# A change to a kernel

A Trainium2 kernel in Tile for eight cores. Each change is traced through the code before it is run; then its result is given, and at the end why.

## The inputs

From the reference program:

~~~python
kernel_name = 'mk_conv_preact_d2_conv_nhwc96_bfefe8'
~~~

The reference program's inputs, by name, type and shape, before any split over the cores:

~~~text
x: bfloat16 [8, 64, 64, 96]
L0_conv_in_proj_w: bfloat16 [384, 96]
L0_conv_conv_w: bfloat16 [192, 1, 3, 3]
L0_conv_conv_b: bfloat16 [192]
L0_conv_x_proj_w: bfloat16 [4, 38, 192]
L0_conv_dt_proj_w: bfloat16 [4, 192, 6]
L0_conv_dt_proj_b: bfloat16 [4, 192]
L0_conv_A_logs: bfloat16 [768, 16]
L0_conv_Ds: bfloat16 [768]
L0_conv_ln_g: bfloat16 [192]
L0_conv_ln_b: bfloat16 [192]
L0_conv_out_proj_w: bfloat16 [96, 192]
L1_conv_W1: bfloat16 [384, 96]
L1_conv_b1: bfloat16 [384]
L1_conv_W2: bfloat16 [96, 384]
L1_conv_b2: bfloat16 [96]
L1_conv_coef: bfloat16 [384, 3]
~~~

## The kernel

This version passes the check below. Parts that the changes do not touch are left out, as marked.

~~~python
import numpy as np
import ml_dtypes
import concourse.bass as bass
from concourse import mybir
from concourse.kernels.custom_comms.mesh import tile_mesh_allgather_device
BF = mybir.dt.bfloat16
F32 = mybir.dt.float32
A = mybir.AluOpType
AF = mybir.ActivationFunctionType
PSUM = bass.MemoryType.PSUM
def input_shard_spec():
    return {"x": (("core_a", "core_b", "hbm"), None, None, None)}
def _resample():
    n = 128
    r = np.ones(n)
    r[33:96] = 0.0
    up = np.zeros((n, 64))
    for j in range(64):
        z = np.zeros(n)
        z[2 * j] = 1.0
        up[:, j] = np.fft.ifft(np.fft.fft(z) * 2 * r).real
    r[32] = 0.5
# ... lines 23 to 28 left out
    return up, dn
def _consts():
    up, dn = _resample()
    c = np.zeros((128, 128 + 128 + 64 + 192 + 192), np.float32)
# ... lines 33 to 44 left out
    for i in range(96):
        for j in range(96):
            if i // 3 == j // 3:
                g[i, j] = 1.0 / 3.0
    return c.astype(ml_dtypes.bfloat16), g
def kernel(tc, ins, outs):
    nc = tc.nc
    V, S, G, T = nc.vector, nc.scalar, nc.gpsimd, nc.tensor
# ... lines 53 to 57 left out
    bc_d = nc.dram_tensor("bc_scratch", (4, 38, 4096), BF)
    HL = 2048
    def small(pool, src, shape, name, rearr=None, f32=True, eng=None):
        t = pool.tile(shape, BF, name=name + "_b")
        (eng or nc.sync).dma_start(out=t[:], in_=src)
        if not f32:
            return t
        t2 = pool.tile(shape, F32, name=name)
        G.tensor_copy(t2[:], t[:])
        return t2
    with tc.tile_pool(name="res", bufs=1) as res:
        wcm = tc.tile_pool(name="w", bufs=1)
        wp = wcm.__enter__()
        K = res.tile([128, 704], BF, name="K")
        nc.sync.dma_start(out=K[:], in_=cd[:, :])
        ident = K[:, 0:128]
        UT = K[:, 128:256]
        DT = K[:, 256:320]
        Cm = K[:, 320:512]
        Cr = K[:, 512:704]
        G96 = res.tile([96, 96], F32, name="G96")
        nc.sync.dma_start(out=G96[:], in_=gd[:, :])
        ones = res.tile([128, 128], BF, name="ones")
        V.memset(ones[:], 1.0)
        sz_m = res.tile([128, 4096], BF, name="sz_m")
        sz_r = res.tile([64, 4096], BF, name="sz_r")
        Ym = res.tile([128, 4096], BF, name="Ym")
        Yr = res.tile([128, 4096], BF, name="Yr")
        WoT_m = res.tile([128, 96], BF, name="WoT_m")
        WoT_r = res.tile([64, 96], BF, name="WoT_r")
        W1T = res.tile([96, 384], BF, name="W1T")
        W2T = res.tile([128, 3, 96], BF, name="W2T")
        W1n = res.tile([128, 3, 96], BF, name="W1n")
        xv = x.rearrange("b h w c -> (b h w) c")
        cb = wp.tile([128, 2], BF, name="cb_b")
        ln = wp.tile([128, 4], BF, name="ln_b")
        dtb_b = wp.tile([128, 6], BF, name="dtb_b")
        Dt_b = wp.tile([128, 6], BF, name="Dt_b")
        Al_b = wp.tile([128, 6, 16], BF, name="Al_b")
        cw_m = wp.tile([128, 9], BF, name="cw_m")
        cw_r = wp.tile([128, 9], BF, name="cw_r")
# ... lines 99 to 106 left out
        qi = [0]
        def ld(o, i):
            q[qi[0] % 2].dma_start(out=o, in_=i)
            qi[0] += 1
# ... lines 111 to 127 left out
        cbf = wp.tile([128, 2], F32, name="cbf")
        V.tensor_copy(cbf[:], cb[:])
        lnf = res.tile([128, 4], F32, name="lnf")
        V.tensor_copy(lnf[:], ln[:])
        dtb = wp.tile([128, 6], F32, name="dtb")
        V.tensor_copy(dtb[:], dtb_b[:])
        Dtf = wp.tile([128, 6], F32, name="Dtf")
        V.tensor_copy(Dtf[:], Dt_b[:])
        An = wp.tile([128, 96], F32, name="An")
        S.activation(An[:], Al_b[:].rearrange("p t n -> p (t n)"), AF.Exp)
        V.tensor_scalar(An[:], An[:], -1.0, None, A.mult)
        cwf_m = wp.tile([128, 9], F32, name="cwf_m")
        V.tensor_copy(cwf_m[:], cw_m[:])
        cwf_r = wp.tile([128, 9], F32, name="cwf_r")
        V.tensor_copy(cwf_r[:], cw_r[:])
        DD = wp.tile([128, 6, 128], BF, name="DD")
        for t in range(6):
            V.tensor_scalar(DD[:, t, :], ident, Dtf[:, t:t + 1], None, A.mult)
        Un = wp.tile([128, 4096], BF, name="Un")
        Uw = wp.tile([128, 4096], BF, name="Uw")
        Ux = wp.tile([128, 4096], BF, name="Ux")
        XPT_m = wp.tile([128, 4, 38], BF, name="XPT_m")
        XPT_r = wp.tile([128, 4, 38], BF, name="XPT_r")
        dtT = wp.tile([6, 4, 192], BF, name="dtT")
        Yx = wp.tile([128, 4096], BF, name="Yx")
        with tc.tile_pool(name="pro", bufs=1) as pp, tc.tile_pool(name="pro2", bufs=2) as pp2, \
                tc.tile_pool(name="psP", bufs=6, space=PSUM) as psP:
            def pst(shape, dt=F32):
                return psP.tile(shape, dt, tag="p", name="pst")
            x_sb = pp.tile([128, 32, 96], BF, name="x_sb")
            xT = pp.tile([96, 4096], BF, name="xT")
            nc.sync.dma_start(out=x_sb[:], in_=xv.rearrange("(j p) c -> p j c", p=128))
            win = pp.tile([128, 4, 96], BF, name="win")
            wi = ins["L0_conv_in_proj_w"]
            ld(win[:, 0, :], wi[0:128])
            ld(win[0:64, 1, :], wi[128:192])
            ld(win[64:128, 1, :], wi[128:192])
            ld(win[:, 2, :], wi[192:320])
            ld(win[0:64, 3, :], wi[320:384])
            xp = pp.tile([38, 4, 256], BF, name="xp")
            xpv = ins["L0_conv_x_proj_w"].rearrange("k c d -> c k d")
            ld(xp[:, :, 0:192], xpv)
            ld(xp[:, :, 192:256], xpv[:, :, 128:192])
            dw_m = pp.tile([128, 4, 6], BF, name="dw_m")
            dw_r = pp.tile([64, 4, 6], BF, name="dw_r")
            dwv = ins["L0_conv_dt_proj_w"].rearrange("k d r -> d k r")
            ld(dw_m[:], dwv[0:128])
            ld(dw_r[:], dwv[128:192])
            wo = pp.tile([96, 192], BF, name="wo")
            ld(wo[:], ins["L0_conv_out_proj_w"][:, :])
            ld(W1n[:], ins["L1_conv_W1"].rearrange("(j p) c -> p j c", p=128))
            w2 = pp.tile([96, 384], BF, name="w2")
            ld(w2[:], ins["L1_conv_W2"][:, :])
            for g in range(4):
                pt = pst([96, 1024], BF)
                for j in range(8):
                    T.transpose(pt[:, j * 128:(j + 1) * 128], x_sb[:, g * 8 + j, :], ident)
                V.tensor_copy(xT[:, g * 1024:(g + 1) * 1024], pt[:])
            st = pp.tile([96, 8, 6], F32, name="st")
            for g in range(8):
                V.bn_stats(st[:, g, :], xT[:, g * 512:(g + 1) * 512])
            mv = pp.tile([96, 2], F32, name="mv")
            V.bn_aggr(mv[:], st[:].rearrange("p a b -> p (a b)"))
            eps5 = wp.tile([128, 1], F32, name="eps5")
            V.memset(eps5[:], 1e-5)
            def group_stats(mv, pool, psget, nm):
                e2 = pool.tile([96, 2], F32, name=nm + "e2")
# ... lines 195 to 199 left out
                gm = pool.tile([96, 4], F32, name=nm + "gm")
# ... lines 201 to 205 left out
                rs = pool.tile([96, 1], F32, name=nm + "rs")
# ... lines 207 to 209 left out
            xn = pp.tile([96, 66, 66], BF, name="xn")
            V.memset(xn[:], 0.0)
            V.tensor_scalar(xn[:, 1:65, 1:65], xT[:].rearrange("p (h w) -> p h w", h=64), gm[:, 0:1], rs1[:, 0:1], A.subtract, A.mult)
            wt_nm = pp.tile([128, 9, 96], BF, name="wt_nm")
            wt_nr = pp.tile([128, 9, 96], BF, name="wt_nr")
# ... lines 215 to 217 left out
            wT_m = pp.tile([96, 9, 128], BF, name="wT_m")
            wT_r = pp.tile([96, 9, 128], BF, name="wT_r")
# ... lines 220 to 225 left out
            wzT = pp.tile([96, 192], BF, name="wzT")
            pt = pst([96, 192], BF)
            T.transpose(pt[:, 0:128], win[:, 2, :], ident)
            T.transpose(pt[:, 128:192], win[0:64, 3, :], ident[0:64, 0:64])
            V.tensor_copy(wzT[:], pt[:])
            V.memset(XPT_r[:], 0.0)
            for k in range(4):
                pt = pst([128, 2, 38], BF)
                T.transpose(pt[:, 0, :], xp[:, k, 0:128], ident[0:38, 0:38])
                T.transpose(pt[:, 1, :], xp[:, k, 128:256], ident[0:38, 0:38])
                V.tensor_copy(XPT_m[:, k, :], pt[:, 0, :])
                o = 64 * (k % 2)
                V.tensor_copy(XPT_r[o:o + 64, k, :], pt[o:o + 64, 1, :])
            pt = pst([6, 4, 192], BF)
            for k in range(4):
                T.transpose(pt[:, k, 0:128], dw_m[:, k, :], ident)
                T.transpose(pt[:, k, 128:192], dw_r[:, k, :], ident[0:64, 0:64])
            V.tensor_copy(dtT[:], pt[:])
            pt = pst([128, 2, 96], BF)
            T.transpose(pt[:, 0, :], wo[:, 0:128], ident[0:96, 0:96])
            T.transpose(pt[0:64, 1, :], wo[:, 128:192], ident[0:96, 0:96])
            V.tensor_copy(WoT_m[:], pt[:, 0, :])
            V.tensor_copy(WoT_r[:], pt[0:64, 1, :])
            pt = pst([96, 384], BF)
            for j in range(3):
                T.transpose(pt[:, j * 128:(j + 1) * 128], W1n[:, j, :], ident)
            V.tensor_copy(W1T[:], pt[:])
            pt = pst([128, 3, 96], BF)
            for j in range(3):
                T.transpose(pt[:, j, :], w2[:, j * 128:(j + 1) * 128], ident[0:96, 0:96])
            V.tensor_copy(W2T[:], pt[:])
            def nat8(ap, i):
                return ap.rearrange("p (t h w) -> p h w t", t=2, w=32)[:, 8 * i:8 * i + 8]
            for i in range(8):
# ... lines 260 to 279 left out
            for k in range(4):
                u = Un if k % 2 == 0 else Uw
                xd = pp2.tile([38, 4096], BF, tag="xd", name="xd")
                for i in range(8):
                    sl = slice(i * 512, (i + 1) * 512)
                    pc = pst([38, 512])
                    T.matmul(pc[:], lhsT=XPT_m[:, k, :], rhs=u[:, sl], start=True, stop=False)
                    T.matmul(pc[:], lhsT=XPT_r[:, k, :], rhs=Ux[:, sl], start=False, stop=True)
                    V.tensor_copy(xd[:, sl], pc[:])
                nc.sync.dma_start(out=bc_d[k], in_=xd[:])
        bcv = bc_d[:, :, :].rearrange("k r (t i) -> k r t i", t=2)
        HW2 = HL // 2
        def ym_w(t, w0, nw):
            return Ym[:].rearrange("p (u h t w) -> p t w u h", u=2, t=2, w=32)[:, t, w0 // 2:(w0 + nw) // 2]
        chunks = []
        for (t, k) in [(0, 0), (2, 2), (1, 1), (3, 3), (4, 0), (5, 2)]:
            back = k >= 2
            for ci, c in enumerate((1, 0) if back else (0, 1)):
                chunks.append(dict(t=t, k=k, back=back, c=c, ci=ci, mixed=t >= 4, U=Ux if t >= 4 else (Un if k % 2 == 0 else Uw)))
        zc = wp.tile([128, 1], BF, name="zc")
        V.memset(zc[:], 0.0)
        with tc.tile_pool(name="lp", bufs=2) as lp, tc.tile_pool(name="l3", bufs=3) as l3, \
                tc.tile_pool(name="l1", bufs=1) as l1, tc.tile_pool(name="l2", bufs=2) as l2, \
                tc.tile_pool(name="psA", bufs=2, space=PSUM) as psA, tc.tile_pool(name="psY", bufs=1, space=PSUM) as psY:
            def prep(q):
                t, k, c, mixed = q["t"], q["k"], q["c"], q["mixed"]
                f = 1 if q["back"] else 0
                cs = slice(c * HW2, (c + 1) * HW2)
                dts, cbs = [], []
                for j in range(2 if mixed else 1):
                    d_ = l1.tile([6, 2, HW2], BF, tag="dts%d" % j, name="dts")
                    nc.sync.dma_start(out=d_[:], in_=bcv[k + j, 0:6, :, cs])
                    dts.append(d_)
                    r_ = l1.tile([16, 2, HW2], BF, tag="bc%d" % j, name="bc")
                    for m in range(2):
                        nc.sync.dma_start(out=r_[:, m, :], in_=bcv[k + j, 6 + 16 * m:22 + 16 * m, f, cs])
                    G.tensor_tensor(r_[:, 0, :], r_[:, 0, :], r_[:, 1, :], A.mult)
                    cbs.append(r_[:, 0, :])
                dl = lp.tile([128, 2, HW2], F32, tag="dl", name="dl")
                du = lp.tile([128, 2, HW2], BF, tag="du", name="du")
                d2 = lp.tile([128, HW2], F32, tag="d2", name="d2")
                cbd = lp.tile([128, HW2], BF, tag="cbd", name="cbd")
                for p in range(2):
                    pd = psA.tile([128, HW2], F32, tag="S", name="pd")
                    for i in range(2):
                        sl = slice(i * 512, (i + 1) * 512)
                        if not mixed:
                            T.matmul(pd[:, sl], lhsT=dtT[:, k, 0:128], rhs=dts[0][:, p, sl], start=True, stop=True)
                        else:
                            for j in range(2):
                                T.matmul(pd[64 * j:64 * j + 64, sl], lhsT=dtT[:, k + j, 128:192], rhs=dts[j][:, p, sl], start=True, stop=True)
                    S.activation(dl[:, p, :], pd[:], AF.Softplus, bias=dtb[:, t:t + 1])
                Uv = q["U"][:].rearrange("p (t i) -> p t i", t=2)[:, :, cs]
                V.tensor_tensor(du[:], dl[:], Uv, A.mult)
                G.tensor_tensor(d2[:], dl[:, 0, :], dl[:, 1, :], A.add)
                pb = psA.tile([128, HW2], F32, tag="S", name="pcb")
                for i in range(2):
                    sl = slice(i * 512, (i + 1) * 512)
                    if not mixed:
                        T.matmul(pb[:, sl], lhsT=ones[0:16, :], rhs=cbs[0][:, sl], start=True, stop=True)
                    else:
                        for j in range(2):
                            T.matmul(pb[64 * j:64 * j + 64, sl], lhsT=ones[0:16, 0:64], rhs=cbs[j][:, sl], start=True, stop=True)
                V.tensor_tensor(cbd[:], du[:, f, :], pb[:], A.mult)
                q.update(dl=dl, du=du, d2=d2, cbd=cbd, Uv=Uv, f=f, cs=cs)
                if q["ci"] == 0:
                    q["hst"] = lp.tile([128, 16], BF, tag="hst", name="hst")
            def pre(st):
                q, n = st["q"], st["n"]
                t, k, f = q["t"], q["k"], q["f"]
                Bb = l3.tile([128, 2, HW2], BF, tag="Bb", name="Bb")
                Cb = l3.tile([128, 2, HW2], BF, tag="Cb", name="Cb")
                for (dst, r) in ((Bb, 6 + n), (Cb, 22 + n)):
                    nj = 2 if q["mixed"] else 1
                    w = 128 // nj
                    for j in range(nj):
                        nc.sync.dma_start(out=dst[w * j:w * j + w], in_=bcv[k + j, r:r + 1, :, q["cs"]].broadcast_to([w, 2, HW2]))
                sc = An[:, t * 16 + n:t * 16 + n + 1]
                a = l3.tile([128, 2, HW2], BF, tag="a", name="a")
                S.activation(a[:], q["dl"][:], AF.Exp, scale=sc)
                a2 = l2.tile([128, HW2], F32, tag="a2", name="a2")
                S.activation(a2[:], q["d2"][:], AF.Exp, scale=sc)
                st.update(Bb=Bb, Cb=Cb, a=a, a2=a2)
            def main(st):
                q, n = st["q"], st["n"]
                f = q["f"]
                s = 1 - f
                a, Bb, Cb, a2 = st["a"], st["Bb"], st["Cb"], st["a2"]
                b = l3.tile([128, 2, HW2], BF, tag="b", name="b")
                V.tensor_tensor(b[:], q["du"][:], Bb[:], A.mult)
                e = l2.tile([128, HW2], BF, tag="e", name="e")
                G.tensor_tensor(e[:], a[:, s, :], b[:, f, :], A.mult)
                ps = psA.tile([128, HW2], F32, tag="S", name="ps")
                for i in range(2):
                    sl = slice(i * 512, (i + 1) * 512)
                    T.matmul(ps[:, sl], lhsT=ident, rhs=b[:, s, sl], start=True, stop=False)
                    T.matmul(ps[:, sl], lhsT=ident, rhs=e[:, sl], start=False, stop=True)
                w = l2.tile([128, HW2], BF, tag="w", name="w")
                (G if n % 4 == 3 else V).tensor_tensor(w[:], a[:, f, :], Cb[:, f, :], A.mult)
                h = l3.tile([128, HW2 + 2], BF, tag="h", name="h")
                first = q["ci"] == 0
                hst = q["hst"][:, n:n + 1]
                carry = HW2 + 1 if q["back"] else 0
                S.copy(h[:, carry:carry + 1], zc[:] if first else hst)
                hm = h[:, 1:HW2 + 1]
                init = 0.0 if first else hst
                if not q["back"]:
                    V.tensor_tensor_scan(hm, a2[:], ps[:], init, A.mult, A.add)
                    hp = h[:, 0:HW2]
                    last = h[:, HW2:HW2 + 1]
                else:
                    V.tensor_tensor_scan(hm[:, ::-1], a2[:, ::-1], ps[:, ::-1], init, A.mult, A.add)
                    hp = h[:, 2:HW2 + 2]
                    last = h[:, 1:2]
                z = l3.tile([128, HW2], BF, tag="z", name="z")
                V.tensor_tensor(z[:], w[:], hp, A.mult)
                v = l3.tile([128, HW2], BF, tag="v", name="v")
                G.tensor_tensor(v[:], hm, Cb[:, s, :], A.mult)
                if first:
                    S.copy(hst, last)
                y = q["y"]
                for i in range(2):
                    sl = slice(i * 512, (i + 1) * 512)
                    T.matmul(y[:, f, sl], lhsT=ident, rhs=z[:, sl], start=(n == 0), stop=False)
                    T.matmul(y[:, s, sl], lhsT=ident, rhs=v[:, sl], start=(n == 0), stop=False)
            def finish(q):
                t, c, f, cs, y = q["t"], q["c"], q["f"], q["cs"], q["y"]
                w0 = c * 32
                for p in range(2):
                    for i in range(2):
                        sl = slice(i * 512, (i + 1) * 512)
                        gs = slice(c * HW2 + i * 512, c * HW2 + (i + 1) * 512)
                        acc = [(DD[:, t, :], q["Uv"][:, p, sl])]
                        if p == f:
                            acc.append((ident, q["cbd"][:, sl]))
                        if t == 2:
                            acc.append((ident, Ym[:].rearrange("p (t i) -> p t i", t=2)[:, p, gs]))
                        elif t in (1, 3):
                            acc.append((ident, ym_w(p, w0 + 16 * i, 16)))
                        elif t == 5:
                            acc.append((ident, Yx[:].rearrange("p (t i) -> p t i", t=2)[:, p, gs]))
                        for m, (l_, r_) in enumerate(acc):
                            T.matmul(y[:, p, sl], lhsT=l_, rhs=r_, start=False, stop=(m == len(acc) - 1))
                if t in (0, 2):
                    S.copy(Ym[:].rearrange("p (t i) -> p t i", t=2)[:, :, cs], y[:])
                elif t in (1, 3):
                    for p in range(2):
                        S.copy(ym_w(p, w0, 32), y[:, p, :].rearrange("p (w u h) -> p w u h", u=2, h=32))
                elif t == 4:
                    S.copy(Yx[:].rearrange("p (t i) -> p t i", t=2)[:, :, cs], y[:])
                else:
                    S.copy(Yr[0:64].rearrange("p (t i) -> p t i", t=2)[:, :, cs], y[0:64])
                    for p in range(2):
                        S.copy(Yr[64:128].rearrange("p (u h t w) -> p t w u h", u=2, t=2, w=32)[:, p, w0 // 2:w0 // 2 + 16],
                               y[64:128, p, :].rearrange("p (w u h) -> p w u h", u=2, h=32))
            steps = [dict(q=q, n=n, i=i) for i, q in enumerate(chunks) for n in range(16)]
            with tc.manual_schedule(engines={mybir.EngineType.Activation}):
                prep(chunks[0])
                LA = 2
                for st in steps[:LA]:
                    pre(st)
                for si, st in enumerate(steps):
                    if st["n"] == 0:
                        st["q"]["y"] = psY.tile([128, 2, HW2], F32, tag="y", name="y")
                    if st["n"] == 8 and st["i"] + 1 < len(chunks):
                        nq = chunks[st["i"] + 1]
                        if nq["ci"] == 1:
                            nq["hst"] = st["q"]["hst"]
                        prep(nq)
                    if si + LA < len(steps):
                        pre(steps[si + LA])
                    main(st)
                    if st["n"] == 15:
                        finish(st["q"])
        wcm.__exit__(None, None, None)
        with tc.tile_pool(name="t1", bufs=1) as tp, tc.tile_pool(name="t3", bufs=3) as t3:
            x1w = tp.tile([64, 96, 64], BF, name="x1w")
            x_w = tp.tile([64, 64, 96], BF, tag="xF", name="x_w")
            nc.scalar.dma_start(out=x_w[:], in_=x.rearrange("b h w c -> (b w) h c"))
            x_t = tp.tile([128, 32, 96], BF, tag="oT", name="x_t")
            nc.sync.dma_start(out=x_t[:], in_=xv.rearrange("(j p) c -> p j c", p=128))
            st2 = tp.tile([96, 8, 6], F32, name="st2")
            coef_b = tp.tile([128, 3, 3], BF, name="coef_b")
            nc.sync.dma_start(out=coef_b[:], in_=ins["L1_conv_coef"].rearrange("(j p) k -> p j k", p=128))
            coef = tp.tile([128, 3, 3], F32, name="coef")
            V.tensor_copy(coef[:], coef_b[:])
            b1_b = tp.tile([128, 3], BF, name="b1_b")
            nc.sync.dma_start(out=b1_b[:], in_=ins["L1_conv_b1"].rearrange("(j p) -> p j", p=128))
            b2bc = tp.tile([64, 96], BF, name="b2bc")
            nc.sync.dma_start(out=b2bc[:], in_=ins["L1_conv_b2"].rearrange("(o c) -> o c", o=1).broadcast_to([64, 96]))
            b1f = tp.tile([128, 3], F32, name="b1f")
            V.tensor_copy(b1f[:], b1_b[:])
            with tc.tile_pool(name="psT", bufs=2, space=PSUM) as psT:
                epsl = tp.tile([128, 1], F32, name="epsl")
                V.memset(epsl[:], 1e-5 * 192.0 * 192.0)
                def par(ap, i):
                    return ap.rearrange("p (t i) -> p t i", t=2)[:, :, i * 256:(i + 1) * 256]
                for i in range(8):
                    ym = psT.tile([128, 512], F32, tag="ym", name="ym")
                    yr = psT.tile([64, 512], F32, tag="yr", name="yr")
# ... lines 480 to 483 left out
                    qm = t3.tile([128, 512], BF, tag="qm", name="qm")
                    qr = t3.tile([64, 512], BF, tag="qr", name="qr")
                    S.activation(qm[:], ym[:], AF.Square)
                    S.activation(qr[:], yr[:], AF.Square)
                    vr = psT.tile([128, 512], F32, tag="vr", name="vr")
                    T.matmul(vr[:], lhsT=ones[:], rhs=qm[:], start=True, stop=False)
                    T.matmul(vr[:], lhsT=ones[0:64, :], rhs=qr[:], start=False, stop=True)
                    lv = t3.tile([128, 512], F32, tag="lv", name="lv")
                    S.activation(lv[:], vr[:], AF.Ln, scale=1.0 / 192.0, bias=epsl[:, 0:1])
                    rs = t3.tile([128, 512], F32, tag="rs", name="rs")
                    S.activation(rs[:], lv[:], AF.Exp, scale=-0.5)
                    tm = t3.tile([128, 512], BF, tag="tm", name="tm")
                    tr = t3.tile([64, 512], BF, tag="tr", name="tr")
# ... lines 497 to 500 left out
                    nm = t3.tile([128, 512], BF, tag="nm", name="nm")
                    V.tensor_tensor(nm[:].rearrange("p (h w t) -> p t h w", t=2, w=32), tm[:].rearrange("p (t h w) -> p t h w", t=2, w=32), par(sz_m[:], i).rearrange("p t (h w) -> p t h w", w=32), A.mult)
                    nr = t3.tile([64, 512], BF, tag="nr", name="nr")
                    V.tensor_tensor(nr[:].rearrange("p (h w t) -> p t h w", t=2, w=32), tr[:].rearrange("p (t h w) -> p t h w", t=2, w=32), par(sz_r[:], i).rearrange("p t (h w) -> p t h w", w=32), A.mult)
                    po = psT.tile([96, 512], F32, tag="vr", name="po")
# ... lines 506 to 510 left out
                    for hh in range(2):
                        px = psT.tile([64, 4, 96], F32, tag="px", name="px")
# ... lines 513 to 519 left out
                mv2 = tp.tile([96, 2], F32, name="mv2")
                V.bn_aggr(mv2[:], st2[:].rearrange("p a b -> p (a b)"))
                gm2, r2 = group_stats(mv2, tp, lambda s: psT.tile(s, F32, tag="px", name="pgs"), "g2")
                W1p = tp.tile([96, 384], BF, name="W1p")
                V.tensor_scalar(W1p[:], W1T[:], r2[:, 0:1], None, A.mult)
                mb = tp.tile([96, 1], BF, name="mb")
                V.tensor_copy(mb[:], gm2[:, 0:1])
                b1p = tp.tile([128, 3], F32, name="b1p")
                v0 = tp.tile([128, 3], F32, name="v0")
                pb = psT.tile([128, 3], F32, tag="px", name="pb")
# ... lines 530 to 534 left out
                vb = tp.tile([128, 3, 64], BF, name="vb")
                W2a = tp.tile([128, 3, 96], BF, name="W2a")
                W2b = tp.tile([128, 3, 96], BF, name="W2b")
# ... lines 538 to 541 left out
                pk = psT.tile([64, 96], F32, tag="ym", name="pk")
                for j in range(3):
                    T.matmul(pk[:], lhsT=vb[:, j, :], rhs=W2T[:, j, :], start=(j == 0), stop=(j == 2))
                kb = tp.tile([64, 96], F32, name="kb")
                V.tensor_tensor(kb[:], pk[:], b2bc[:], A.add)
                pq = psT.tile([96, 96], F32, tag="yr", name="pq")
                for j in range(3):
                    T.matmul(pq[:], lhsT=W1n[:, j, :], rhs=W2a[:, j, :], start=(j == 0), stop=(j == 2))
                GT = tp.tile([96, 96], BF, name="GT")
                V.tensor_scalar(GT[:], pq[:], r2[:, 0:1], None, A.mult)
            with tc.tile_pool(name="psU", bufs=4, space=PSUM) as psU:
                E = tp.tile([64, 128, 96], BF, tag="Eg", name="E")
                upX = tp.tile([96, 128, 128], BF, tag="big", name="upX")
                ev = [0]
                def evac(o, i):
                    if ev[0] % 2 == 0:
                        S.copy(o, i)
                    else:
                        V.tensor_copy(o, i)
                    ev[0] += 1
                for c4 in range(24):
                    pu = psU.tile([64, 4, 128], F32, tag="u", name="pu")
# ... lines 564 to 566 left out
                for w4 in range(32):
                    pu = psU.tile([96, 4, 128], F32, tag="u", name="pu")
# ... lines 569 to 571 left out
                x1k = tp.tile([64, 96, 64], BF, name="x1k")
                G.tensor_tensor(x1k[:], x1w[:], kb[:].unsqueeze(2).broadcast_to([64, 96, 64]), A.add)
            with tc.tile_pool(name="psV", bufs=6, space=PSUM) as psV, tc.tile_pool(name="psG", bufs=2, space=PSUM) as psG:
                g = tp.tile([128, 96, 128], BF, tag="Eg", name="g")
                for w4 in range(32):
                    sq = t3.tile([128, 3, 512], BF, tag="sq", name="sq")
                    ux = upX[:, w4 * 4:w4 * 4 + 4, :].rearrange("p w h -> p (w h)")
                    for j in range(3):
                        ph = psV.tile([128, 512], F32, tag="h", name="ph")
                        T.matmul(ph[:], lhsT=W1p[:, j * 128:(j + 1) * 128], rhs=ux, start=True, stop=True)
                        if j == 2:
                            hb = t3.tile([128, 512], BF, tag="hb", name="hb")
# ... lines 584 to 587 left out
                    pg = psG.tile([128, 4, 96], F32, tag="g", name="pg")
# ... lines 589 to 593 left out
            F = tp.tile([128, 96, 64], BF, tag="xF", name="F")
            oT = tp.tile([128, 32, 96], BF, tag="oT", name="oT")
            with tc.tile_pool(name="psD", bufs=4, space=PSUM) as psD:
                for c8 in range(12):
                    pf = psD.tile([128, 8, 64], F32, tag="f", name="pf")
# ... lines 599 to 601 left out
                for cg in range(6):
                    pf = psD.tile([128, 16, 32], F32, tag="f", name="pf")
# ... lines 604 to 609 left out
            every = tp.tile([128, 8, 3072], BF, tag="big", name="every")
# ... lines 611 to 616 left out
~~~

## The check

Each version is built for the chip and then run in the instruction-level simulator with its race detector on. The run must end, and the outputs must be finite and agree with the reference within bounds. A version can fail by a data race, a semaphore race, a deadlock, NaN or inf, wrong values, a read of memory that it has not written, or a refusal by the build. The simulator fills memory that was never written with NaN and refuses most reads of bytes that still belong to an earlier tile. Tile gives a tile its slot at its first write; tiles of one tag take their slots in the order in which the code first writes them, while other ready work may be reordered; a deadlock over slots is found when the kernel is built.

## Change 1, to the kernel above

~~~diff
--- before.py
+++ after.py
@@ -56,6 +56,7 @@
     x = ins["x"]
     out = outs[0]
     bc_d = nc.dram_tensor("bc_scratch", (4, 38, 4096), BF)
+    cb_d = nc.dram_tensor("cb_scratch", (4, 2048), BF)
     HL = 2048
     def small(pool, src, shape, name, rearr=None, f32=True, eng=None):
         t = pool.tile(shape, BF, name=name + "_b")
@@ -148,7 +149,7 @@
         Ux = wp.tile([128, 4096], BF, name="Ux")
         XPT_m = wp.tile([128, 4, 38], BF, name="XPT_m")
         XPT_r = wp.tile([128, 4, 38], BF, name="XPT_r")
-        dtT = wp.tile([6, 4, 192], BF, name="dtT")
+        dtT = wp.tile([12, 6, 128], BF, name="dtT")
         Yx = wp.tile([128, 4096], BF, name="Yx")
         with tc.tile_pool(name="pro", bufs=1) as pp, tc.tile_pool(name="pro2", bufs=2) as pp2, \
                 tc.tile_pool(name="psP", bufs=6, space=PSUM) as psP:
@@ -168,11 +169,13 @@
             xpv = ins["L0_conv_x_proj_w"].rearrange("k c d -> c k d")
             ld(xp[:, :, 0:192], xpv)
             ld(xp[:, :, 192:256], xpv[:, :, 128:192])
-            dw_m = pp.tile([128, 4, 6], BF, name="dw_m")
-            dw_r = pp.tile([64, 4, 6], BF, name="dw_r")
+            dw = pp.tile([128, 6, 12], BF, name="dw")
+            V.memset(dw[:], 0.0)
             dwv = ins["L0_conv_dt_proj_w"].rearrange("k d r -> d k r")
-            ld(dw_m[:], dwv[0:128])
-            ld(dw_r[:], dwv[128:192])
+            ld(dw[:, 0:4, 0:6], dwv[0:128])
+            for k in range(4):
+                o = k % 2
+                ld(dw[64 * o:64 * o + 64, 4 + k // 2, 6 * o:6 * o + 6], dwv[128:192, k, :])
             wo = pp.tile([96, 192], BF, name="wo")
             ld(wo[:], ins["L0_conv_out_proj_w"][:, :])
             ld(W1n[:], ins["L1_conv_W1"].rearrange("(j p) c -> p j c", p=128))
@@ -236,10 +239,9 @@
                 V.tensor_copy(XPT_m[:, k, :], pt[:, 0, :])
                 o = 64 * (k % 2)
                 V.tensor_copy(XPT_r[o:o + 64, k, :], pt[o:o + 64, 1, :])
-            pt = pst([6, 4, 192], BF)
-            for k in range(4):
-                T.transpose(pt[:, k, 0:128], dw_m[:, k, :], ident)
-                T.transpose(pt[:, k, 128:192], dw_r[:, k, :], ident[0:64, 0:64])
+            pt = pst([12, 6, 128], BF)
+            for k in range(6):
+                T.transpose(pt[:, k, :], dw[:, k, :], ident)
             V.tensor_copy(dtT[:], pt[:])
             pt = pst([128, 2, 96], BF)
             T.transpose(pt[:, 0, :], wo[:, 0:128], ident[0:96, 0:96])
@@ -287,6 +289,17 @@
                     T.matmul(pc[:], lhsT=XPT_r[:, k, :], rhs=Ux[:, sl], start=False, stop=True)
                     V.tensor_copy(xd[:, sl], pc[:])
                 nc.sync.dma_start(out=bc_d[k], in_=xd[:])
+                fk = k // 2
+                rr = pp2.tile([16, 2, 2048], BF, tag="rr", name="rr")
+                for m in range(2):
+                    nc.scalar.dma_start(out=rr[:, m, :], in_=bc_d[k, 6 + 16 * m:22 + 16 * m, fk * 2048:(fk + 1) * 2048])
+                G.tensor_tensor(rr[:, 0, :], rr[:, 0, :], rr[:, 1, :], A.mult)
+                cbr = pp2.tile([1, 2048], BF, tag="cbr", name="cbr")
+                for i in range(4):
+                    pc = pst([1, 512])
+                    T.matmul(pc[:], lhsT=ones[0:16, 0:1], rhs=rr[:, 0, i * 512:(i + 1) * 512], start=True, stop=True)
+                    V.tensor_copy(cbr[:, i * 512:(i + 1) * 512], pc[:])
+                nc.scalar.dma_start(out=cb_d[k:k + 1, :], in_=cbr[:])
         bcv = bc_d[:, :, :].rearrange("k r (t i) -> k r t i", t=2)
         HW2 = HL // 2
         def ym_w(t, w0, nw):
@@ -299,109 +312,123 @@
         zc = wp.tile([128, 1], BF, name="zc")
         V.memset(zc[:], 0.0)
         with tc.tile_pool(name="lp", bufs=2) as lp, tc.tile_pool(name="l3", bufs=3) as l3, \
-                tc.tile_pool(name="l1", bufs=1) as l1, tc.tile_pool(name="l2", bufs=2) as l2, \
+                tc.tile_pool(name="l1", bufs=1) as l1, tc.tile_pool(name="l2", bufs=2) as l2, tc.tile_pool(name="l4", bufs=4) as l4, \
                 tc.tile_pool(name="psA", bufs=2, space=PSUM) as psA, tc.tile_pool(name="psY", bufs=1, space=PSUM) as psY:
+            def prep_load(q):
+                t, k, c = q["t"], q["k"], q["c"]
+                q["f"] = f = 1 if q["back"] else 0
+                q["cs"] = cs = slice(c * HW2, (c + 1) * HW2)
+                nj = 2 if q["mixed"] else 1
+                w = 128 // nj
+                q["dts"] = d_ = l1.tile([12, 2, HW2], BF, tag="dts", name="dts")
+                for j in range(nj):
+                    nc.sync.dma_start(out=d_[6 * j:6 * j + 6], in_=bcv[k + j, 0:6, :, cs])
+                if q["ci"] == 0:
+                    q["hst"] = lp.tile([128, 16], BF, tag="hst", name="hst")
+            def cb_load(q):
+                k, cs = q["k"], q["cs"]
+                nj = 2 if q["mixed"] else 1
+                w = 128 // nj
+                q["cbd"] = cbd = lp.tile([128, HW2], BF, tag="cbd", name="cbd")
+                for j in range(nj):
+                    nc.sync.dma_start(out=cbd[w * j:w * j + w, :], in_=cb_d[k + j:k + j + 1, cs].broadcast_to([w, HW2]))
+            def cb_mul(q):
+                V.tensor_tensor(q["cbd"][:], q["cbd"][:], q["du"][:, q["f"], :], A.mult)
             def prep(q):
-                t, k, c, mixed = q["t"], q["k"], q["c"], q["mixed"]
-                f = 1 if q["back"] else 0
-                cs = slice(c * HW2, (c + 1) * HW2)
-                dts, cbs = [], []
-                for j in range(2 if mixed else 1):
-                    d_ = l1.tile([6, 2, HW2], BF, tag="dts%d" % j, name="dts")
-                    nc.sync.dma_start(out=d_[:], in_=bcv[k + j, 0:6, :, cs])
-                    dts.append(d_)
-                    r_ = l1.tile([16, 2, HW2], BF, tag="bc%d" % j, name="bc")
-                    for m in range(2):
-                        nc.sync.dma_start(out=r_[:, m, :], in_=bcv[k + j, 6 + 16 * m:22 + 16 * m, f, cs])
-                    G.tensor_tensor(r_[:, 0, :], r_[:, 0, :], r_[:, 1, :], A.mult)
-                    cbs.append(r_[:, 0, :])
+                t, cs, f = q["t"], q["cs"], q["f"]
+                kk = 12 if q["mixed"] else 6
                 dl = lp.tile([128, 2, HW2], F32, tag="dl", name="dl")
                 du = lp.tile([128, 2, HW2], BF, tag="du", name="du")
                 d2 = lp.tile([128, HW2], F32, tag="d2", name="d2")
-                cbd = lp.tile([128, HW2], BF, tag="cbd", name="cbd")
+                pd = psY.tile([128, 2, HW2], F32, tag="y", name="pd")
                 for p in range(2):
-                    pd = psA.tile([128, HW2], F32, tag="S", name="pd")
                     for i in range(2):
                         sl = slice(i * 512, (i + 1) * 512)
-                        if not mixed:
-                            T.matmul(pd[:, sl], lhsT=dtT[:, k, 0:128], rhs=dts[0][:, p, sl], start=True, stop=True)
-                        else:
-                            for j in range(2):
-                                T.matmul(pd[64 * j:64 * j + 64, sl], lhsT=dtT[:, k + j, 128:192], rhs=dts[j][:, p, sl], start=True, stop=True)
-                    S.activation(dl[:, p, :], pd[:], AF.Softplus, bias=dtb[:, t:t + 1])
+                        T.matmul(pd[:, p, sl], lhsT=dtT[0:kk, t, :], rhs=q["dts"][0:kk, p, sl], start=True, stop=True)
+                S.activation(dl[:], pd[:], AF.Softplus, bias=dtb[:, t:t + 1])
                 Uv = q["U"][:].rearrange("p (t i) -> p t i", t=2)[:, :, cs]
-                V.tensor_tensor(du[:], dl[:], Uv, A.mult)
-                G.tensor_tensor(d2[:], dl[:, 0, :], dl[:, 1, :], A.add)
-                pb = psA.tile([128, HW2], F32, tag="S", name="pcb")
-                for i in range(2):
-                    sl = slice(i * 512, (i + 1) * 512)
-                    if not mixed:
-                        T.matmul(pb[:, sl], lhsT=ones[0:16, :], rhs=cbs[0][:, sl], start=True, stop=True)
+                q.update(dl=dl, du=du, d2=d2, Uv=Uv)
+            def prep2(q):
+                V.tensor_tensor(q["du"][:], q["dl"][:], q["Uv"], A.mult)
+                G.tensor_tensor(q["d2"][:], q["dl"][:, 0, :], q["dl"][:, 1, :], A.add)
+            def bcast(dst, q, r, par):
+                nj = 2 if q["mixed"] else 1
+                w = 128 // nj
+                for j in range(nj):
+                    if par is None:
+                        nc.sync.dma_start(out=dst[w * j:w * j + w], in_=bcv[q["k"] + j, r:r + 1, :, q["cs"]].broadcast_to([w, 2, HW2]))
                     else:
-                        for j in range(2):
-                            T.matmul(pb[64 * j:64 * j + 64, sl], lhsT=ones[0:16, 0:64], rhs=cbs[j][:, sl], start=True, stop=True)
-                V.tensor_tensor(cbd[:], du[:, f, :], pb[:], A.mult)
-                q.update(dl=dl, du=du, d2=d2, cbd=cbd, Uv=Uv, f=f, cs=cs)
+                        nc.sync.dma_start(out=dst[w * j:w * j + w], in_=bcv[q["k"] + j, r:r + 1, par, q["cs"]].broadcast_to([w, HW2]))
+            def ldB(st):
+                st["B"] = l3.tile([128, 2, HW2], BF, tag="Bb", name="Bb")
+                bcast(st["B"], st["q"], 6 + st["n"], None)
+            def ldCf(st):
+                st["Cf"] = l3.tile([128, HW2], BF, tag="Cf", name="Cf")
+                bcast(st["Cf"], st["q"], 22 + st["n"], st["q"]["f"])
+            def ldCs(st):
+                st["Cs"] = l3.tile([128, HW2], BF, tag="Cs", name="Cs")
+                bcast(st["Cs"], st["q"], 22 + st["n"], 1 - st["q"]["f"])
+            def asc(st):
+                i = st["q"]["t"] * 16 + st["n"]
+                return An[:, i:i + 1]
+            def expa(st):
+                st["a"] = l3.tile([128, 2, HW2], BF, tag="a", name="a")
+                S.activation(st["a"][:], st["q"]["dl"][:], AF.Exp, scale=asc(st))
+            def expa2(st):
+                st["a2"] = l3.tile([128, HW2], F32, tag="a2", name="a2")
+                S.activation(st["a2"][:], st["q"]["d2"][:], AF.Exp, scale=asc(st))
+            def mulb(st):
+                st["b"] = l3.tile([128, 2, HW2], BF, tag="b", name="b")
+                V.tensor_tensor(st["b"][:], st["q"]["du"][:], st["B"][:], A.mult)
+            def mule(st):
+                f = st["q"]["f"]
+                st["e"] = l2.tile([128, HW2], BF, tag="e", name="e")
+                G.tensor_tensor(st["e"][:], st["a"][:, 1 - f, :], st["b"][:, f, :], A.mult)
+            def mulw(st, eng):
+                f = st["q"]["f"]
+                st["w"] = l3.tile([128, HW2], BF, tag="w", name="w")
+                eng.tensor_tensor(st["w"][:], st["a"][:, f, :], st["Cf"][:], A.mult)
+            def pairsum(st):
+                s_ = 1 - st["q"]["f"]
+                st["S"] = psA.tile([128, HW2], F32, tag="S", name="ps")
+                for (src, fl) in ((st["b"][:, s_, :], True), (st["e"][:], False)):
+                    for i in range(2):
+                        sl = slice(i * 512, (i + 1) * 512)
+                        T.matmul(st["S"][:, sl], lhsT=ident, rhs=src[:, sl], start=fl, stop=not fl)
+            def carry_in(st):
+                q = st["q"]
+                st["h"] = l3.tile([128, HW2 + 2], BF, tag="h", name="h")
+                c0 = HW2 + 1 if q["back"] else 0
+                S.copy(st["h"][:, c0:c0 + 1], zc[:] if q["ci"] == 0 else q["hst"][:, st["n"]:st["n"] + 1])
+            def carry_out(st):
+                q = st["q"]
                 if q["ci"] == 0:
-                    q["hst"] = lp.tile([128, 16], BF, tag="hst", name="hst")
-            def pre(st):
-                q, n = st["q"], st["n"]
-                t, k, f = q["t"], q["k"], q["f"]
-                Bb = l3.tile([128, 2, HW2], BF, tag="Bb", name="Bb")
-                Cb = l3.tile([128, 2, HW2], BF, tag="Cb", name="Cb")
-                for (dst, r) in ((Bb, 6 + n), (Cb, 22 + n)):
-                    nj = 2 if q["mixed"] else 1
-                    w = 128 // nj
-                    for j in range(nj):
-                        nc.sync.dma_start(out=dst[w * j:w * j + w], in_=bcv[k + j, r:r + 1, :, q["cs"]].broadcast_to([w, 2, HW2]))
-                sc = An[:, t * 16 + n:t * 16 + n + 1]
-                a = l3.tile([128, 2, HW2], BF, tag="a", name="a")
-                S.activation(a[:], q["dl"][:], AF.Exp, scale=sc)
-                a2 = l2.tile([128, HW2], F32, tag="a2", name="a2")
-                S.activation(a2[:], q["d2"][:], AF.Exp, scale=sc)
-                st.update(Bb=Bb, Cb=Cb, a=a, a2=a2)
-            def main(st):
-                q, n = st["q"], st["n"]
-                f = q["f"]
-                s = 1 - f
-                a, Bb, Cb, a2 = st["a"], st["Bb"], st["Cb"], st["a2"]
-                b = l3.tile([128, 2, HW2], BF, tag="b", name="b")
-                V.tensor_tensor(b[:], q["du"][:], Bb[:], A.mult)
-                e = l2.tile([128, HW2], BF, tag="e", name="e")
-                G.tensor_tensor(e[:], a[:, s, :], b[:, f, :], A.mult)
-                ps = psA.tile([128, HW2], F32, tag="S", name="ps")
-                for i in range(2):
-                    sl = slice(i * 512, (i + 1) * 512)
-                    T.matmul(ps[:, sl], lhsT=ident, rhs=b[:, s, sl], start=True, stop=False)
-                    T.matmul(ps[:, sl], lhsT=ident, rhs=e[:, sl], start=False, stop=True)
-                w = l2.tile([128, HW2], BF, tag="w", name="w")
-                (G if n % 4 == 3 else V).tensor_tensor(w[:], a[:, f, :], Cb[:, f, :], A.mult)
-                h = l3.tile([128, HW2 + 2], BF, tag="h", name="h")
-                first = q["ci"] == 0
-                hst = q["hst"][:, n:n + 1]
-                carry = HW2 + 1 if q["back"] else 0
-                S.copy(h[:, carry:carry + 1], zc[:] if first else hst)
-                hm = h[:, 1:HW2 + 1]
-                init = 0.0 if first else hst
+                    c0 = 1 if q["back"] else HW2
+                    S.copy(q["hst"][:, st["n"]:st["n"] + 1], st["h"][:, c0:c0 + 1])
+            def scan(st):
+                q = st["q"]
+                init = 0.0 if q["ci"] == 0 else q["hst"][:, st["n"]:st["n"] + 1]
+                hm, a2, ps = st["h"][:, 1:HW2 + 1], st["a2"], st["S"]
                 if not q["back"]:
                     V.tensor_tensor_scan(hm, a2[:], ps[:], init, A.mult, A.add)
-                    hp = h[:, 0:HW2]
-                    last = h[:, HW2:HW2 + 1]
                 else:
                     V.tensor_tensor_scan(hm[:, ::-1], a2[:, ::-1], ps[:, ::-1], init, A.mult, A.add)
-                    hp = h[:, 2:HW2 + 2]
-                    last = h[:, 1:2]
-                z = l3.tile([128, HW2], BF, tag="z", name="z")
-                V.tensor_tensor(z[:], w[:], hp, A.mult)
-                v = l3.tile([128, HW2], BF, tag="v", name="v")
-                G.tensor_tensor(v[:], hm, Cb[:, s, :], A.mult)
-                if first:
-                    S.copy(hst, last)
-                y = q["y"]
-                for i in range(2):
-                    sl = slice(i * 512, (i + 1) * 512)
-                    T.matmul(y[:, f, sl], lhsT=ident, rhs=z[:, sl], start=(n == 0), stop=False)
-                    T.matmul(y[:, s, sl], lhsT=ident, rhs=v[:, sl], start=(n == 0), stop=False)
+            def mulz(st):
+                hp = st["h"][:, 2:HW2 + 2] if st["q"]["back"] else st["h"][:, 0:HW2]
+                st["z"] = l4.tile([128, HW2], BF, tag="z", name="z")
+                V.tensor_tensor(st["z"][:], st["w"][:], hp, A.mult)
+            def mulv(st):
+                st["v"] = l4.tile([128, HW2], BF, tag="v", name="v")
+                G.tensor_tensor(st["v"][:], st["h"][:, 1:HW2 + 1], st["Cs"][:], A.mult)
+            def ysum(st):
+                q = st["q"]
+                f, n = q["f"], st["n"]
+                if n == 0:
+                    q["y"] = psY.tile([128, 2, HW2], F32, tag="y", name="y")
+                for (src, p) in ((st["z"], f), (st["v"], 1 - f)):
+                    for i in range(2):
+                        sl = slice(i * 512, (i + 1) * 512)
+                        T.matmul(q["y"][:, p, sl], lhsT=ident, rhs=src[:, sl], start=(n == 0), stop=False)
             def finish(q):
                 t, c, f, cs, y = q["t"], q["c"], q["f"], q["cs"], q["y"]
                 w0 = c * 32
@@ -433,24 +460,59 @@
                         S.copy(Yr[64:128].rearrange("p (u h t w) -> p t w u h", u=2, t=2, w=32)[:, p, w0 // 2:w0 // 2 + 16],
                                y[64:128, p, :].rearrange("p (w u h) -> p w u h", u=2, h=32))
             steps = [dict(q=q, n=n, i=i) for i, q in enumerate(chunks) for n in range(16)]
-            with tc.manual_schedule(engines={mybir.EngineType.Activation}):
-                prep(chunks[0])
-                LA = 2
-                for st in steps[:LA]:
-                    pre(st)
-                for si, st in enumerate(steps):
-                    if st["n"] == 0:
-                        st["q"]["y"] = psY.tile([128, 2, HW2], F32, tag="y", name="y")
-                    if st["n"] == 8 and st["i"] + 1 < len(chunks):
-                        nq = chunks[st["i"] + 1]
-                        if nq["ci"] == 1:
-                            nq["hst"] = st["q"]["hst"]
-                        prep(nq)
-                    if si + LA < len(steps):
-                        pre(steps[si + LA])
-                    main(st)
-                    if st["n"] == 15:
-                        finish(st["q"])
+            NS = len(steps)
+            def at(fn, i, *a):
+                if 0 <= i < NS:
+                    fn(steps[i], *a)
+            E_ = mybir.EngineType
+            with tc.manual_schedule(engines={E_.Activation, E_.DVE, E_.Pool, E_.PE, E_.SP}):
+                for q in chunks:
+                    q["f"] = 1 if q["back"] else 0
+                for q in chunks[:2]:
+                    prep_load(q)
+                    if q["ci"] == 1:
+                        q["hst"] = chunks[0]["hst"]
+                    prep(q)
+                    prep2(q)
+                    cb_load(q)
+                for s in range(-4, NS + 2):
+                    at(ldB, s + 4)
+                    at(ldCf, s + 3)
+                    at(ldCs, s + 1)
+                    at(expa, s + 3)
+                    at(expa2, s + 2)
+                    at(carry_out, s - 1)
+                    at(carry_in, s + 1)
+                    at(scan, s)
+                    at(mulb, s + 2)
+                    at(mulz, s)
+                    pw = 0 <= s + 1 < NS and steps[s + 1]["n"] % 4 == 3
+                    if not pw:
+                        at(mulw, s + 1, V)
+                    at(mule, s + 1)
+                    at(mulv, s - 1)
+                    if pw:
+                        at(mulw, s + 1, G)
+                    at(pairsum, s + 1)
+                    at(ysum, s - 2)
+                    if s - 2 >= 0 and steps[s - 2]["n"] == 4:
+                        i = steps[s - 2]["i"]
+                        for m in ((0, 1) if i == 0 else (i + 1,)):
+                            if m < len(chunks):
+                                cb_mul(chunks[m])
+                    if s - 2 >= 0 and steps[s - 2]["n"] == 8:
+                        i = steps[s - 2]["i"] + 2
+                        if i < len(chunks):
+                            if chunks[i]["ci"] == 1:
+                                chunks[i]["hst"] = chunks[i - 1]["hst"]
+                            prep_load(chunks[i])
+                    if s - 2 >= 0 and steps[s - 2]["n"] == 15:
+                        i = steps[s - 2]["i"]
+                        finish(chunks[i])
+                        if i + 2 < len(chunks):
+                            prep(chunks[i + 2])
+                            prep2(chunks[i + 2])
+                            cb_load(chunks[i + 2])
         wcm.__exit__(None, None, None)
         with tc.tile_pool(name="t1", bufs=1) as tp, tc.tile_pool(name="t3", bufs=3) as t3:
             x1w = tp.tile([64, 96, 64], BF, name="x1w")
~~~

### Trace

1. Hunks in order.
 - DRAM `cb_d` (4, 2048) is added.
 - `dtT` becomes [12, 6, 128].
 - `dw_m`/`dw_r` become one zeroed `dw` [128, 6, 12] with five loads and six transposes into `pt` [12, 6, 128].
 - The k loop gains `rr`, `cbr` (pool pp2), a [1, 512] PSUM tile of tag "p", and DMAs through `bc_d` and `cb_d`.
 - `prep`/`pre`/`main` become many stage functions. Tag "y" in psY now also holds `pd`; a2 and w go to l3, z and v to l4 (4 slots), Cb splits into Cf and Cs, and dts is one l1 tag.
 - The driver becomes a skewed loop, `range(-4, NS + 2)`, with five engines under `manual_schedule`.

2. `dtT` contents. For t = 0..3 the chunk table has t equal to k, and `dw[:, 0:4, 0:6]` holds dwv[0:128], so rows 0:6 of `dtT[:, t, :]` are the old `dtT[:, k, 0:128]`. For t = 4, k = 0 lands on partitions 0:64, columns 0:6, and k = 1 on partitions 64:128, columns 6:12. The transpose is block diagonal. `dts` rows 0:6 come from k and rows 6:12 from k+1, so K = 12 gives each half its own product. t = 5 takes k = 2, 3 the same way. Is any unwritten element read? `V.memset(dw[:], 0.0)` fills the rest, and an unmixed chunk uses `kk` = 6, matching the six rows loaded.

3. `pt` [12, 6, 128] in BF is 1536 bytes, inside one 2 KiB bank, with even runs of 128. The Trainium skill says 2-byte transposes land at their own addresses in that form.

4. `cb_d` contents. `fk = k // 2` is 0 for k = 0, 1 and 1 for k = 2, 3, equal to f (`back = k >= 2`) for every chunk, and for both j of a mixed one. Rows 6:22 and 22:38 are multiplied on GpSimd in SBUF, and a ones column sums 16 rows to [1, 512] in F32. Four copies fill `cbr`, then row k is stored. `cb_load` reads row k+j at `cs`, columns 0:1024 or 1024:2048, inside 2048. The sum is now rounded to bf16 before the multiply by du; that is one rounding of one term in an output already in bf16, a small change.

5. Who orders the DRAM round trips? `bc_d[k]` is stored on sync and read on scalar, and the Trainium skill says queues do not order such DMAs; a completion wait is needed. Tile records RAW dependencies and emits the semaphores. The main loop's `bcv` loads have the same relation to the same stores, so tracking of a `dram_tensor` is already exercised, and `cb_d` is the same kind of object.

6. Space. lp is 2·(8192+4096+4096+2048+32) = 36928 before and after. l3 was 3·22532 = 67596 and is 3·24580 = 73740. l1 falls from 16384 to 4096, l2 from 16384 to 4096, and l4 adds 16384. Sum: 137292 before, 135244 after. The prologue gains 2·(8192+4096) = 24 KiB in a phase whose printed tiles total about 126 KiB. PSUM is 2·2 banks plus 4, eight as before.

7. Does the order within an iteration recycle any slot too early? Iteration s, with the tile replaced and its last use:
 - B(s+4) replaces B(s+1), read by mulb at s-1.
 - Cf(s+3) replaces Cf(s), read by mulw at s-1.
 - Cs(s+1) replaces Cs(s-2), read by mulv at s-1.
 - a(s+3) replaces a(s), read by mulw and mule at s-1.
 - a2(s+2) replaces a2(s-1), read by scan at s-1.
 - h(s+1) replaces h(s-2), last read by mulv and carry_out at s-1.
 - b(s+2) replaces b(s-1), read by pairsum at s-2.
 - e(s+1) replaces e(s-1), same pairsum.
 - w(s+1) replaces w(s-2), read by mulz at s-2.
 - S(s+1) replaces S(s-1), scanned at s-1.
 - z(s) replaces z(s-4), read by ysum at s-2; v(s-1) replaces v(s-5), read at s-3.

 Every release precedes its allocation in emission order, so in-order engines form no cycle.

8. Are producers emitted first? Step 0: B at s=-4, a and Cf at -3, a2 and b at -2, then w, e, S, h and Cs at -1, scan and z at 0, v at 1, ysum at 2. At the end, s = NS+1 runs ysum(NS-1) and `finish(chunks[11])`. A middle trip, step 32 (chunk 2): mulb at s=30 and expa at 29, after `prep2` of chunk 2 at s=17.

9. The one psY slot: pd(0), pd(1), then y(0) from s=2. At s=17 `finish(chunks[0])` comes before `prep(chunks[2])`, whose pd is drained by the Softplus, and y(1) starts at s=18. Could pd come between y's partial sums? No: `n == 15` and `n == 0` are adjacent iterations. Each start=True covers one 512-column bank, so no other group's bits are cleared.

10. Chunk state. dts(i+2) loads at s = 16i+10, after prep(i+1) at 16i+1. dl, du and d2 of i+2 are written at 16i+17; the last readers for chunk i are emitted by 16i+13. `cb_mul` covers 0 and 1 at s=6, then i+1, always after its load and before its `finish`. cbd(i+2) is loaded after `finish(i)`. hst column n is written by carry_out one iteration after its scan and read 14 or 15 iterations later; chunk 1 gets chunk 0's tile explicitly, later odd chunks get `chunks[i - 1]["hst"]`.

11. Does `for q in chunks` harm anything? It rebinds kernel-level `q`, which `ld` indexes. Printed code after the loop uses `nc.sync` and `nc.scalar`, and no printed later line calls `ld`; the left-out tail lines are not guessed at. The stage functions take q as a parameter or local.

12. Engine legality: GpSimd touches only SBUF, VectorE takes one PSUM input at most, and operand starts are partition 0 for the compute that the change adds. The `cbd` multiply in place has equal element positions.

13. No fault found. The riskiest new access is pd sharing psY with y; the order of `finish(chunks[i])` before `prep(chunks[i + 2])`, with ysum at n == 0 an iteration later, closes it. The remaining doubt is the five-engine manual schedule and the unseen tail. The forecast is a pass.

Verdict before the run: it passes the check (chance of passing: 83 in 100).

### Result

The version passed the check.

## Why change 1 passed

A near version deadlocked:

~~~text
concourse.bass_interp.DeadlockException: Deadlock detected!
Tile cbd_1284 (needed by I-1286, InstDMACopy from kernel.py::327) is waiting for a slot of tag 'cbd' (without tag= or offset=, a tile's tag is its name) of pool 'lp' (bufs=2); all of that tag's slots are held by cbd_857, cbd_874.
Tile a_1393 (needed by I-1394, InstActivation from kernel.py::370) is waiting for a slot of tag 'a' (without tag= or offset=, a tile's tag is its name) of pool 'l3' (bufs=3); all of that tag's slots are held by a_1294, a_1327, a_1360.
If the tiles on a line above must be live at the same time, raise bufs= for their tag or give some of them another tag.
[cut]
~~~

From that version to this one (the hunks that bear on the fault; 3 others are left out):

~~~diff
--- before.py
+++ after.py
@@ -322,10 +322,17 @@
                 w = 128 // nj
                 q["dts"] = d_ = l1.tile([12, 2, HW2], BF, tag="dts", name="dts")
+                for j in range(nj):
+                    nc.sync.dma_start(out=d_[6 * j:6 * j + 6], in_=bcv[k + j, 0:6, :, cs])
+                if q["ci"] == 0:
+                    q["hst"] = lp.tile([128, 16], BF, tag="hst", name="hst")
+            def cb_load(q):
+                k, cs = q["k"], q["cs"]
+                nj = 2 if q["mixed"] else 1
+                w = 128 // nj
                 q["cbd"] = cbd = lp.tile([128, HW2], BF, tag="cbd", name="cbd")
                 for j in range(nj):
-                    nc.sync.dma_start(out=d_[6 * j:6 * j + 6], in_=bcv[k + j, 0:6, :, cs])
                     nc.sync.dma_start(out=cbd[w * j:w * j + w, :], in_=cb_d[k + j:k + j + 1, cs].broadcast_to([w, HW2]))
-                if q["ci"] == 0:
-                    q["hst"] = lp.tile([128, 16], BF, tag="hst", name="hst")
+            def cb_mul(q):
+                V.tensor_tensor(q["cbd"][:], q["cbd"][:], q["du"][:, q["f"], :], A.mult)
             def prep(q):
                 t, cs, f = q["t"], q["cs"], q["f"]
@@ -501,4 +513,5 @@
                             prep(chunks[i + 2])
                             prep2(chunks[i + 2])
+                            cb_load(chunks[i + 2])
         wcm.__exit__(None, None, None)
         with tc.tile_pool(name="t1", bufs=1) as tp, tc.tile_pool(name="t3", bufs=3) as t3:
~~~

The easiest place to break was `cbd`, a tag with two slots in `lp` whose load sits in SP's manually fixed order. In the passing version `cb_load(chunks[i + 2])` is issued only after `finish(chunks[i])`, whose matmul on `q["cbd"][:, sl]` is the last read of the old tile. The slot is therefore released by work that nothing behind that load on SP has to feed.

The near version put the `cbd` DMA inside `prep_load`, called when `steps[s - 2]["n"] == 8`, so at s = 10 for chunk 2. The message shows `cbd_1284` waiting while `cbd_857` and `cbd_874` hold both slots; these are likely chunks 2, 0 and 1. Chunk 0's tile is freed only by `finish` at s = 17.

Behind the blocked DMA on SP stand the loads of s = 11 onward, among them `ldCf` of step 14 and `ldB` of step 15. `mulw` of step 14 cannot run without its `Cf`, so that step's `a` stays held and `expa` of step 17 (likely `a_1393`) finds no slot. Step 15 cannot reach `ysum`, so `finish` never comes.

The rule, from the message and the code: a write into a full tag waits, and an engine under `manual_schedule` keeps its written order.

The trace in hindsight. The forecast was right. Step 10 decided it: "cbd(i+2) is loaded after `finish(i)`" is the ordering the near version lacked. It did not add that an early load would stall SP for every later `B`, `Cf` and `Cs`, and step 13 called the shared psY slot riskier; that slot is closed too, by step 9. The recounts agree: 137292 and 135244 bytes, the slot reuses of step 7, s = 17 and 18 in step 9. No step that the forecast rests on is false; step 6's "about 126 KiB" is a slip of unit, since the printed tiles total about 126,600 bytes, or near 124 KiB. The pass settles the doubts about the five-engine schedule in the simulator and about the rebinding of `q` against the left-out tail (step 11). It settles nothing about the chip.

To carry over. When a load is hoisted in a manually ordered DMA queue, check that the last reader of the slot it reuses does not depend on loads queued behind it.
